# A change to a kernel

A Trainium2 kernel in raw Bass. Each change is traced through the code before it is run; then its result is given, and at the end why.

## The inputs

From the reference program:

~~~python
kernel_name = 'mk_adaln_d1_jaxref_r8_02c83b'
~~~

The reference program's inputs, by name, type and shape:

~~~text
L0_attn_x: float32 [2, 512, 512]
L0_attn_wq: float32 [512, 4096]
L0_attn_wk: float32 [512, 1024]
L0_attn_wv: float32 [512, 1024]
L0_attn_wo: float32 [4096, 512]
L0_ffn_w12: float32 [1024, 512]
L0_ffn_b12: float32 [1024]
L0_ffn_w3: float32 [512, 512]
L0_ffn_b3: float32 [512]
L0_c: float32 [2, 512]
L0_wmod: float32 [512, 3072]
~~~

## The kernel

This version passes the check below. Parts that the changes do not touch are left out, as marked.

~~~python
import concourse.bass as bass
from concourse import mybir
from contextlib import ExitStack
import numpy as np
B, T, HID = 2, 512, 512
H, KV, HD = 32, 8, 128
FF = 512
P = 128
TT = T // P
KC = HID // P
REP = H // KV
EPS = 1e-5
SCALE = 1.0 / float(np.sqrt(HD))
MASKED = -1.0e30
HIGHEST = 3.0e38
SLOTS = B * TT
ORDER = [0, 3, 1, 2]
QT = 4
W32 = P // QT
HALF = HD // 2
PLACES = [2, 4]
CHUNKS = {0: [(0, 1)], 1: [(0, 2)], 2: [(0, 2), (2, 3)], 3: [(0, 2), (2, 4)]}
CHUNKS_BEFORE = [sum(len(CHUNKS[ORDER[r]]) for r in range(s)) for s in range(TT + 1)]
# ... lines 24 to 30 stand in the diff
MOVES = 16 * QT
def adaln_block(nc, x, wq, wk, wv, wo, w12, b12, w3, b3, c, wmod, cos_t, sin_t, mask_t, ident_t, out):
    f32, f32r, i32 = mybir.dt.float32, mybir.dt.float32r, mybir.dt.int32
    ALU, ACT = mybir.AluOpType, mybir.ActivationFunctionType
    x_tiles = x.rearrange("b (i p) f -> p (b i) f", p=P)
    out_tiles = out.rearrange("b (i p) f -> p (b i) f", p=P)
    wq_v = wq.rearrange("(k p) n -> p k n", p=P)
    wk_v = wk.rearrange("(k p) n -> p k n", p=P)
    wv_v = wv.rearrange("(k p) n -> p k n", p=P)
    wo_v = wo.rearrange("(h p) n -> p h n", p=P)
    wmod_v = wmod.rearrange("(p k) n -> p k n", p=P)
    w12_v = w12.rearrange("(m p) k -> p m k", p=P)
    w3_v = w3.rearrange("(n p) m -> p n m", p=P)
    spread = nc.dram_tensor("spread_dram", (2, QT, W32, REP, T), f32).ap()
    f_dram = nc.dram_tensor("f_dram", (2, F_ROWS, P, HID), f32).ap()
    gates_dram = nc.dram_tensor("gates_dram", (2, B, HID), f32).ap()
    st = ExitStack()
    with st:
        def sb(name, shape, dt=f32):
            return st.enter_context(nc.sbuf_tensor(name, shape, dt))
        def over(name, shape, dt=f32):
            with nc.sbuf_tensor(name, shape, dt) as t:
                return t
        def sem(name):
            return st.enter_context(nc.semaphore(name))
# ... lines 56 to 59 left out
        acc = sb("acc", [P, B * TT, HID])
        hT = [sb(f"hT_{s}", [P, KC, B * T], f32r) for s in ("hi", "lo")]
        x4_e1 = over("x4_e1", [P, KC, HID])
        wq_hi_sb = sb("wq_hi_sb", [P, KC, REP * HD], f32r)
        wq_raw = over("wq_raw", [P, KC, REP * HD])
        wq_s = [wq_hi_sb, sb("wq_lo_sb", [P, KC, REP * HD], f32r)]
        x_ring = over("x_ring", [P, TT, HID])
# ... lines 67 to 73 left out
        wo_hi_sb = sb("wo_hi_sb", [P, REP, HID], f32r)
        wo_raw = over("wo_raw", [P, REP, HID])
        wo_s = [wo_hi_sb, sb("wo_lo_sb", [P, REP, HID], f32r)]
        y_tmp = over("y_tmp", [P, TT, HID])
        attn = [sb(f"attn_{s}", [P, 2, REP * P], f32r) for s in ("hi", "lo")]
        pT, pT_raw = [[None, None], [None, None]], [None, None]
        for par in range(2):
            shape = [P, REP, PLACES[par], P]
# ... lines 82 to 93 left out
        for half in range(2):
            for s in range(2):
# ... lines 96 to 98 left out
                qT[s][half] = sb(f"qT_{s}{half}", [P, T // W32, REP, W32], f32r)
# ... lines 100 to 131 left out
        wq_in = [sem(f"wq_in{h}") for h in range(REP)]
# ... lines 133 to 135 left out
        dve_chain, zeros_made = sem("dve_chain"), sem("zeros_made")
# ... lines 137 to 139 left out
        stats_made, moments_ready, norm_ready = sem("stats_made"), sem("moments_ready"), sem("norm_ready")
        x_normed, x_turned = sem("x_normed"), sem("x_turned")
        h_ready, h_hi, h_lo = ([sem(f"h_{s}{b}") for b in range(B)] for s in ("ready", "hi", "lo"))
        k_proj, q_proj, roped, rope_sum, rope_hi, rope_lo = (
            sem("k_proj"), sem("q_proj"), sem("roped"), sem("rope_sum"), sem("rope_hi"), sem("rope_lo"))
# ... lines 145 to 151 left out
        wo_made, wo_added = sem("wo_made"), sem("wo_added")
        w12_in, w3_in = [sem(f"w12_in{i}") for i in range(KC)], sem("w3_in")
        f_in, f_turned, f_hi, f_lo, f_out = sem("f_in"), sem("f_turned"), sem("f_hi"), sem("f_lo"), sem("f_out")
        gates_made, gates_out, gate_in = sem("gates_made"), sem("gates_out"), [sem(f"gate_in{a}") for a in range(3)]
        xr_in = [sem(f"xr_in{i}") for i in range(TT)]
        x_gated, x1_made, x1_normed, h2_turned, h2_ready, h2_hi, h2_lo = (
            sem("x_gated"), sem("x1_made"), sem("x1_normed"), sem("h2_turned"), sem("h2_ready"),
# ... lines 159 to 173 left out
        gate_w = [[gate_a0[:, :], sin_sb[:, :]], [gate_k[:, b, :] for b in range(B)]]
# ... lines 175 to 189 left out
        def need(eng, s, per, g, off):
            if isinstance(g, int):
                if per * g + off > 0:
                    eng.wait_ge(s, per * g + off)
            elif per + off > 0:
                eng.wait_ge(s, g * per + off)
            else:
                assert per * (KV - 2) + off <= 0
        def tile_of(s):
            return ORDER[s % TT]
        def width(s, t):
            return W32 * (QT * tile_of(s) + t + 1)
        def rope_q_at(s):
            return s + (s > 0) + (s > TT)
        def rope_k_at(s):
            return rope_q_at(s) + 1
        def chunks_to(s):
            return CHUNKS_UNIT * (s // TT) + CHUNKS_BEFORE[s % TT]
        def query_of(s):
            u = (s + 5) // 4
            return u // 2, u % 2, u % 2, (s + 5) % 4
        def rope_rows(n, dims):
            rows = rope_tmp[:, n % 2, 0, :]
            return rows if dims == 2 else rows.rearrange("p (t w) -> p t w", w=W32)
        def row_tile(n):
            return TT * (n // TT) + ORDER[n % TT]
        def w12_block(s, k, u):
            return w12T[s][:, (KC * u + k) * P:(KC * u + k + 1) * P]
        def w3_columns(s, m):
# ... lines 219 to 224 stand in the diff
            m = SLOTS * g + s
            return F_SLOTS.index(m) if m in F_SLOTS else None
        def slot_rows(par, t, n):
            return probs[par][:, :, :, t, :].rearrange("p a c s -> p (a c) s")[:, n[0]:n[1], :]
        def prob_rows(s, t):
            i, par = tile_of(s), s % 2
            first = QT * (PLACES[par] - 1 - i)
            return slot_rows(par, t, (first, first + QT * i + t + 1))
        block = st.enter_context(nc.Block())
        @block.sync
        def _(sp):
            def load_wmod(m, part=slice(0, KC), done=None):
                sp.dma_start(wmod_blocks[m][:, part, :],
                             wmod_v[:, part, m * HID:(m + 1) * HID]).then_inc(done or wmod_in[m], 16)
            def load_wmod_halves(m):
                load_wmod(m, slice(0, KC // 2), wmod_half_in[m])
                load_wmod(m, slice(KC // 2, KC))
            def load_wq(g, h):
                at = g * (REP * HD) + h * HD
                sp.dma_start(wq_raw[:, :, h * HD:(h + 1) * HD], wq_v[:, :, at:at + HD]).then_inc(wq_in[h], 16)
            def load_wk(g):
                sp.dma_start(wk_raw[:, :, :], wk_v[:, :, g * HD:(g + 1) * HD]).then_inc(wk_in, 16)
            def load_wv(g):
                sp.dma_start(wv_raw[:, :, :], wv_v[:, :, g * HD:(g + 1) * HD]).then_inc(wv_in, 16)
            def load_wo(g):
                sp.dma_start(wo_raw[:, :, :], wo_v[:, g * REP:(g + 1) * REP, :]).then_inc(wo_in, 16)
            def blocks_to_dram(g, s):
# ... lines 252 to 254 left out
                for h in range(REP):
# ... lines 256 to 264 left out
            for i in range(2):
                sp.dma_start(acc[:, 2 * i:2 * i + 2, :], x_tiles[:, 2 * i:2 * i + 2, :]).then_inc(x_in[i], 16)
            load_wmod_halves(0)
            load_wmod_halves(1)
            sp.dma_start(acc[:, TT:2 * TT, :], x_tiles[:, TT:2 * TT, :]).then_inc(x_in[2], 16)
# ... lines 270 to 296 left out
            def load_gate(a, b):
                sp.dma_start(gate_w[a][b], gates_dram[a, b:b + 1, :].to_broadcast([P, HID])).then_inc(gate_in[a + b * (1 - a) * 2], 16)
            def load_row(n):
                sp.dma_start(x_ring[:, n % TT, :], x_tiles[:, row_tile(n), :]).then_inc(xr_in[n % TT], 16)
            def group(g, first=False, last=False):
                for s in range(SLOTS):
# ... lines 303 to 306 left out
                    if fresh(v):
                        sp.wait_ge(q_proj, REP * (v - 1) + r + 1)
                        load_wq(UNITS[v][0], r)
                        if r == 1:
                            sp.wait_ge(k_proj, v)
                            load_wk(UNITS[v][0])
                        if r == 3:
                            sp.wait_ge(v_proj, v)
                            load_wv(UNITS[v][0])
                    if s == 2 and first:
                        sp.wait_ge(mod_made, 4)
                        load_wo(0)
                    if r == 3 and fresh(m // TT):
                        sp.wait_ge(wo_made, m - 3)
                        load_wo(UNITS[m // TT][0])
                    if g == KV - 2 and s == 0:
# ... lines 323 to 325 left out
                    if s == 1 and last:
                        sp.wait_ge(k_proj, B * KV)
                        for n in range(2):
                            load_row(n)
                    if s == 3 and last:
                        sp.wait_ge(roped, ROPE_GROUP * KV)
                        load_gate(0, 1)
                        sp.wait_ge(v_proj, B * KV)
                        for n in range(2, TT):
                            load_row(n)
                    if s == 4 and last:
                        for n in range(2):
                            load_w12(n)
                        sp.wait_ge(v_turned, B * KV)
                        sp.dma_start(b3_w, b3.rearrange("(a n) -> a n", a=1).to_broadcast([P, HID])).then_inc(b3_in, 16)
                    if s == 5 and last:
                        sp.wait_ge(scores_ready, QT * (SLOTS * KV - TT))
                        for b in range(B):
                            load_gate(1, b)
                        for n in range(2, KC):
                            load_w12(n)
                    if not (first and s == 0):
                        blocks_to_keys(g, s - 1)
                    blocks_to_dram(g, s)
                    if f_row_at(g, s + 1) is not None and r == 0:
                        load_f_rows(f_row_at(g, s + 1), m // TT + 1)
                    if f_row_at(g, s) is not None:
                        store_f_rows(f_row_at(g, s))
                    if g == 1 and s == 0:
                        for a in range(2):
                            sp.wait_ge(gates_made, a + 1)
                            for b in range(B):
                                sp.dma_start(gates_dram[a, b, :].rearrange("(k p) -> p k", p=P), gate[:, a * KC:(a + 1) * KC, b],
                                             allow_slow_non_contiguous=True).then_inc(gates_out, 16)
            group(0, first=True)
            for g in range(1, KV - 1):
                group(g)
            group(KV - 1, last=True)
            blocks_to_keys(KV - 1, SLOTS - 1)
            sp.wait_ge(scores_ready, QT * SLOTS * KV)
# ... lines 366 to 373 stand in the diff
                    sp.wait_ge(y_made_pool, POOL_SUMS.index(w - TT) + 1)
                else:
                    sp.wait_ge(y_made, w + 1 - sum(TT + i < w for i in POOL_SUMS))
                sp.dma_start(out_tiles[:, w, :], acc[:, w, :]).then_inc(y_stored, 16)
            sp.wait_ge(y_stored, 16 * B * TT)
        @block.tensor
        def _(pe):
            def product(dst, lhs, rhs, chunks, ready=None):
                todo = [(cc, a, b) for cc in chunks for a, b in PARTS]
                for k, (cc, a, b) in enumerate(todo):
                    if ready is not None and k % len(PARTS) == 0:
                        pe.wait_ge(ready, cc + 1)
                    last = pe.matmul(dst, lhs(a, cc), rhs(b, cc), start=(k == 0), stop=(k == len(todo) - 1))
                return last
            def modulation(m):
                pe.wait_ge(wmod_in[m], 16)
                for n in range(KC):
                    at = 2 * (KC * m + n)
                    for k in range(KC):
                        last = pe.matmul(o_bank[:, at:at + 2], wmod_blocks[m][:, k, n * P:(n + 1) * P],
                                         c_silu[:, :, k], start=(k == 0), stop=(k == KC - 1))
                last.then_inc(mod_made, 1)
            def project_k(b, ready=None):
                product(x_bank[:, :], lambda a, k: wk_s[a][:, k, :],
                        lambda a, k: hT[a][:, k, b * T:(b + 1) * T], range(KC), ready).then_inc(k_proj, 1)
# ... lines 399 to 408 left out
            def slot_query(g, s):
                v, h = (SLOTS * g + s + 5) // TT, (s + 5) % TT
                need(pe, roped, ROPE_GROUP, g, ROPE_FIRST + rope_q_at(s) - (1 if s % TT == 1 else 0))
                pe.wait_ge(wq_lo, REP * LOAD[v] + h + 1)
                project_q(q_bank[:, :], batch_of(v), h)
            def scores(g, s):
                b, i = s // TT, tile_of(s)
                if s % TT == 0:
                    need(pe, rope_lo, ROPE_GROUP, g, (ROPE_FIRST - 1) if s == 0 else ROPE_FIRST + rope_q_at(2) + 1)
# ... lines 418 to 435 left out
                last.then_inc(attn_done, 1)
            def project_out(g, s, dst=None):
                need(pe, attn_lo, SLOTS, g, s + 1)
                dst = dst or out_bank
                need(pe, wo_added, SLOTS, g, s)
                for h in range(REP):
                    if s % TT == 0:
                        pe.wait_ge(wo_lo, REP * LOAD[(SLOTS * g + s) // TT] + h + 1)
                    for a, bb in PARTS:
                        last = pe.matmul(dst[:, :], attn[a][:, s % 2, h * P:(h + 1) * P], wo_s[bb][:, h, :],
                                         start=(h == 0 and (a, bb) == PARTS[0]), stop=(h == REP - 1 and (a, bb) == PARTS[-1]))
                last.then_inc(wo_made, 1)
            def turn_f(u):
                pe.wait_ge(f_in, 16 * (u + 1))
                for k in range(KC):
                    last = pe.transpose(x_bank[:, k * P:(k + 1) * P], vT[:, k * P:(k + 1) * P], ident[:, :])
                last.then_inc(f_turned, 1)
            def group(g, first=False, last=False):
                for s in range(TT if last else SLOTS):
                    r = s % TT
                    scores(g, s)
                    if first and s == 1:
                        modulation(4)
                    if first and s == 2:
                        modulation(5)
# ... lines 461 to 467 stand in the diff
                        need(pe, wk_lo, 1, 0, 1 + LOAD[v])
                        need(pe, v_lo, 2, g, 1 + s // TT)
# ... lines 470 to 481 stand in the diff
                    if first and s == 3:
# ... lines 483 to 489 stand in the diff
                        need(pe, v_lo, 2, g, 2 + s // TT)
                        turn_f(u)
                    if s != 3 and not (first and s < 4):
                        project_out(g, s - 4)
            def last_unit():
                g = KV - 1
                scores(g, 4)
                attend(g, 1)
                project_out(g, 0)
                scores(g, 5)
                turn_x1(0, (0, 1))
                attend(g, 2)
                turn_x1(0, (2, 3))
                project_out(g, 1)
                scores(g, 6)
                attend(g, 3)
                project_out(g, 2)
                up(0, 0)
                scores(g, 7)
                attend(g, 4)
                project_out(g, 3)
                up(0, 1)
                attend(g, 5)
                up(0, 2)
                project_out(g, 4)
                attend(g, 6)
                project_out(g, 5)
                up(0, 3)
                attend(g, 7)
                project_out(g, 6)
                project_out(g, 7)
            def turn_x(b, chunks):
                for k in chunks:
                    if b == 1:
                        pe.wait_ge(h_ready[0], k + 1)
                    for i in range(TT):
                        last = pe.transpose(s_banks[k][:, i * P:(i + 1) * P],
                                            acc[:, TT * b + i, k * P:(k + 1) * P], ident[:, :])
# ... lines 528 to 565 left out
            pe.wait_ge(roped, 2)
# ... lines 567 to 572 left out
            pe.wait_ge(roped, 3)
# ... lines 574 to 577 left out
            pe.wait_ge(roped, 4)
# ... lines 579 to 581 left out
            group(0, first=True)
            for g in range(1, KV - 1):
                group(g)
            group(KV - 1, last=True)
            def turn_x1(b, chunks):
                pe.wait_ge(x1_normed, TT * (b + 1))
                for k in chunks:
# ... lines 589 to 592 left out
                    if b == 1 and k == 2:
                        pe.wait_ge(wo_added, SLOTS * KV)
# ... lines 595 to 597 left out
            def up(b, m):
# ... lines 599 to 605 left out
                if u == 2:
                    pe.wait_ge(rows_maxed, QT * SLOTS * KV)
# ... lines 608 to 641 left out
        def _(dve):
            chain = [0]
            def link(ins):
                chain[0] += 1
                ins.then_inc(dve_chain, 1)
                dve.wait_ge(dve_chain, chain[0])
            def rotate(src, ring):
                a, b = rope_tmp[:, ring, 0, :], rope_tmp[:, ring, 1, :]
                nc.vector.tensor_tensor(a, src[:, :], cos_sb[:, :], ALU.mult)
                nc.vector.tensor_tensor(b[0:HALF, :], src[HALF:HD, :], sin_sb[HALF:HD, :], ALU.mult)
                nc.vector.tensor_tensor(b[HALF:HD, :], src[0:HALF, :], sin_sb[0:HALF, :], ALU.mult).then_inc(roped, 1)
            def rotate_q(g, s):
                n = ROPE_FIRST + rope_q_at(s)
                need(dve, q_proj, SLOTS, g, s + 6)
                need(dve, rope_lo, ROPE_GROUP, g, n - 1)
                rotate(q_bank, n % 2)
            def rotate_k(g, s):
                n = ROPE_FIRST + rope_k_at(s)
                need(dve, k_proj, 2, g, 2 + s // TT)
                need(dve, rope_lo, ROPE_GROUP, g, n - 1)
                rotate(x_bank, n % 2)
            def maxima(g, s):
# ... lines 664 to 666 left out
                for t in range(QT):
                    need(dve, scores_ready, QT * SLOTS, g, QT * s + t + 1)
                    n = width(s, t)
                    nc.vector.tensor_tensor_reduce(
                        prob_rows(s, t), s_banks[t][:, 0:n].rearrange("p (j s) -> p j s", s=W32),
                        mask_sb[:, T - n:T].rearrange("p (j s) -> p j s", s=W32),
                        -SCALE, HIGHEST, ALU.add, ALU.min, neg_max[:, par, t:t + 1]).then_inc(rows_maxed, 1)
# ... lines 674 to 689 left out
            def v_low(g, b, off):
                need(dve, v_hi, 2, g, off)
                nc.vector.tensor_tensor(k_flat[1][:, b, :], x_bank[:, :], k_flat[0][:, b, :].bitcast(f32),
                                        ALU.subtract).then_inc(v_lo, 1)
            def add_out(g, s, first=False, src=None):
                w = TT * batch_of((SLOTS * g + s) // TT) + tile_of(s)
                src = src or out_bank
                need(dve, wo_made, SLOTS, g, s + 1)
                if first:
                    nc.vector.tensor_copy(acc[:, w, :], src[:, :]).then_inc(wo_added, 1)
                else:
                    nc.vector.tensor_tensor(acc[:, w, :], src[:, :], acc[:, w, :], ALU.add).then_inc(wo_added, 1)
            def group(g, first=False, last=False):
                for s in range(TT if last else SLOTS):
                    r = s % TT
                    maxima(g, s)
                    if first and s == 3:
                        read_modulation()
                    if not (first and s < 5):
                        add_out(g, s - 5, first=first or (g == 1 and s < 5))
                    invert(g, s)
                    if not (last and s == 3):
                        rotate_q(g, s)
                    turn_blocks(g, s)
                    if r == 0:
# ... lines 715 to 722 stand in the diff
                g = KV - 1
# ... lines 724 to 735 stand in the diff
                turn_blocks(g, 5)
                h2_low(0)
                h2_low(1)
                attn_low(g, 2)
                maxima(g, 6)
                add_out(g, 1)
                invert(g, 6)
                h2_low(2)
                h2_low(3)
                turn_blocks(g, 6)
                attn_low(g, 3)
                maxima(g, 7)
                add_out(g, 2)
                invert(g, 7)
                gate_up(0)
                turn_blocks(g, 7)
                attn_low(g, 4)
                add_out(g, 3)
                gate_up(1)
                attn_low(g, 5)
                add_out(g, 4)
                attn_low(g, 6)
                gate_up(2)
                add_out(g, 5)
                attn_low(g, 7)
                add_out(g, 6)
                x1_stats(4)
                x1_stats(5)
                add_out(g, 7)
                gate_up(3)
                x1_stats(6)
                x1_stats(7)
                norm_scale(1, B + 2)
                finish(0)
            def moments_of(b, done):
                dve.wait_ge(stats_made, TT * done)
                for w in range(TT * b, TT * (b + 1)):
                    last = nc.vector.bn_aggr(moments[:, w, :], stats[:, w, :])
                last.then_inc(moments_ready, 1)
                dve.wait_ge(moments_ready, done)
            def norm_scale(b, done):
                moments_of(b, done)
                w = slice(TT * b, TT * (b + 1))
                v, y, t = var_eps[:, w, :], rstd[:, w, :], newton[:, w, :]
                link(nc.vector.tensor_scalar(v, moments[:, w, 1:2], EPS, None, ALU.add))
                link(nc.vector.tensor_scalar(y.bitcast(i32), v.bitcast(i32), -0.5, float(0x5f3759df), ALU.mult, ALU.add))
                for _ in range(3):
                    link(nc.vector.tensor_tensor(t, y, y, ALU.mult))
                    link(nc.vector.scalar_tensor_tensor(out=t, in0=t, scalar=-0.5, in1=v, op0=ALU.mult, op1=ALU.mult))
# ... lines 785 to 790 stand in the diff
                                        f_hi_sb[:, :, :].rearrange("p k t -> p (k t)").bitcast(f32),
# ... lines 792 to 798 stand in the diff
                nc.vector.tensor_tensor(parts[1][at], src, parts[0][at].bitcast(f32), ALU.subtract).then_inc(done, 1)
            def h_low(k):
                low_part(hT, (slice(None), k, slice(T, 2 * T)), h_tmp[1][k], h_hi[1], k + 1, h_lo[1])
            nc.vector.memset(zeros, 0.0).then_inc(zeros_made, 1)
            dve.wait_ge(c_exped, 1)
            link(nc.vector.tensor_scalar(c_exp[:, :, :], c_exp[:, :, :], 1.0, None, ALU.add))
            link(nc.vector.reciprocal(c_silu[:, :, :], c_exp[:, :, :]))
            nc.vector.tensor_tensor(c_silu[:, :, :], c_silu[:, :, :], cT[:, :, :], ALU.mult).then_inc(c_ready, 1)
            def norm_x(b):
                for w in range(TT * b, TT * (b + 1)):
                    nc.vector.tensor_scalar(acc[:, w, :], acc[:, w, :], moments[:, w, 0:1], rstd[:, w, :],
                                            ALU.subtract, ALU.mult).then_inc(x_normed, 1)
            for w in range(TT):
                if w % 2 == 0:
                    dve.wait_ge(x_in[w // 2], 16)
                nc.vector.bn_stats(stats[:, w, :], acc[:, w, :]).then_inc(stats_made, 1)
            norm_scale(0, 1)
            norm_x(0)
            dve.wait_ge(x_in[2], 16)
            for w in range(TT, 2 * TT):
                nc.vector.bn_stats(stats[:, w, :], acc[:, w, :]).then_inc(stats_made, 1)
            dve.wait_ge(mod_made, 2)
            link(nc.vector.tensor_copy(mod[:, 0:2 * KC, :].rearrange("p m b -> p (m b)"), o_bank[:, 0:4 * KC]))
            nc.vector.tensor_scalar(one_plus[:, 0:KC, :], mod[:, KC:2 * KC, :], 1.0, None, ALU.add).then_inc(mod_ready, 1)
            for k in range(KC + 1):
# ... lines 824 to 837 left out
            norm_scale(1, 2)
# ... lines 839 to 852 left out
            def read_modulation():
                dve.wait_ge(mod_made, 6)
                link(nc.vector.tensor_copy(mod[:, 2 * KC:6 * KC, :].rearrange("p m b -> p (m b)"), o_bank[:, 4 * KC:12 * KC]))
                nc.vector.tensor_scalar(one_plus[:, KC:2 * KC, :], mod[:, 4 * KC:5 * KC, :], 1.0, None, ALU.add).then_inc(mod_read, 1)
            def gates():
                for a, m in enumerate((2, 5)):
# ... lines 859 to 861 left out
                    link(nc.vector.tensor_scalar(sign, src, 0.0, 2.0, ALU.is_ge, ALU.mult))
                    link(nc.vector.tensor_scalar(sign, sign, -1.0, None, ALU.add))
                    link(nc.vector.tensor_tensor(size, src, sign, ALU.mult))
                    link(nc.vector.tensor_scalar(size, size, 0.25, None, ALU.max))
                    nc.vector.tensor_tensor(size, size, sign, ALU.mult).then_inc(gates_made, 1)
            group(0, first=True)
            gates()
            group(1)
            for g in range(2, KV - 1):
                group(g)
            group(KV - 1, last=True)
# ... lines 873 to 876 left out
            def gate_up(u):
# ... lines 878 to 881 left out
                link(nc.vector.tensor_scalar(e, e, 1.0, None, ALU.add))
                link(nc.vector.reciprocal(y, e))
                link(nc.vector.scalar_tensor_tensor(out=e, in0=x1b[:, :], scalar=b12T[:, m:m + 1], in1=y,
                                                    op0=ALU.add, op1=ALU.mult))
                dve.wait_ge(up_made, 2 * (u + 1))
                nc.vector.scalar_tensor_tensor(out=y, in0=x2b[:, :], scalar=b12T[:, KC + m:KC + m + 1], in1=e,
                                               op0=ALU.add, op1=ALU.mult).then_inc(x4_made, 1)
            def finish(b):
                if b == 1:
                    dve.wait_ge(y_made, TT)
                for i in range(TT + 1):
                    if i < TT:
                        dve.wait_ge(down_made, TT * b + i + 1)
                        nc.vector.tensor_tensor(y_tmp[:, i, :], down_banks[i][:, :], gate_w[1][b], ALU.mult).then_inc(down_gated, 1)
                    if i >= 1 and (b == 0 or i - 1 not in POOL_SUMS):
# ... lines 897 to 899 left out
                        nc.vector.tensor_tensor(acc[:, w, :], acc[:, w, :], y_tmp[:, i - 1, :], ALU.add).then_inc(y_made, 1)
# ... lines 901 to 905 left out
        def _(act):
# ... lines 907 to 917 left out
            def wo_high(n, h):
                act.wait_ge(wo_in, 16 * (n + 1))
                split_hi(wo_s[0][:, h, :], wo_raw[:, h, :], wo_hi)
# ... lines 921 to 941 left out
            def rotated_high(g, n, dst):
                need(act, rope_sum, ROPE_GROUP, g, n + 1)
                split_hi(dst, rope_rows(n, len(dst.shape)), rope_hi)
            def q_high(g, s):
# ... lines 946 to 948 left out
                rotated_high(g, ROPE_FIRST + rope_q_at(s), qT[0][ring][:, :, h, :])
            def k_high(g, s):
                rotated_high(g, ROPE_FIRST + rope_k_at(s), kT[0][(s // TT + 1) % B][:, :])
# ... lines 952 to 971 left out
                if u > 0:
                    act.wait_ge(f_out, 32 * u)
                split_hi(f_hi_sb[:, :, :].rearrange("p k t -> p (k t)"), x_bank[:, :], f_hi)
            def norm_x1(b):
                act.wait_ge(norm_ready, B + b + 1)
                if b == 0:
                    act.wait_ge(rope_lo, ROPE_GROUP * KV)
                if b == 1:
                    act.wait_ge(h2_turned, KC)
                for w in range(TT * b, TT * (b + 1)):
                    nc.scalar.activation(xn2[:, w % TT, :], acc[:, w, :], ACT.Identity, bias=shift[:, w, :],
                                         scale=rstd[:, w, :]).then_inc(x1_normed, 1)
            def group(g, first=False, last=False):
                for s in range(TT if last else SLOTS):
                    r = s % TT
                    exponents(g, s)
                    q_high(g, s - 1)
                    if r == 1:
                        k_high(g, s - 1)
                    v = (SLOTS * g + s) // TT
                    if r == 0 and (s > 0 or not first) and (v == 1 or fresh(v - 1)):
                        for n in range(REP):
                            wo_high(LOAD[v - 1], n)
                    normalise(g, s)
                    if first and s == 3:
# ... lines 997 to 1010 stand in the diff
                    w = (SLOTS * g + s + SLOTS - 1) // TT
                    if fresh(w):
                        wq_high(LOAD[w], (s - 1) % TT)
                        if r == 2:
                            wk_high(LOAD[w])
                        if r == 0:
                            wv_high(LOAD[w])
# ... lines 1018 to 1025 stand in the diff
                norm_x1(0)
                exponents(g, 5)
                normalise(g, 5)
                modulate_x1(0, (0, 1))
                probs_high(g, 3)
                attn_high(g, 2)
                exponents(g, 6)
                modulate_x1(0, (2, 3))
                normalise(g, 6)
                probs_high(g, 4)
                attn_high(g, 3)
                exponents(g, 7)
                up_exp(0)
                normalise(g, 7)
                probs_high(g, 5)
                attn_high(g, 4)
                x4_high(0)
                for n in range(REP):
                    wo_high(LOAD[15], n)
                up_exp(1)
                probs_high(g, 6)
                attn_high(g, 5)
                x4_high(1)
                up_exp(2)
                probs_high(g, 7)
# ... lines 1051 to 1086 left out
            def modulate_x1(b, chunks):
                if b == 1:
                    act.wait_ge(wo_made, SLOTS * KV)
# ... lines 1090 to 1105 left out
            group(0, first=True)
            for g in range(1, KV - 1):
                group(g)
            group(KV - 1, last=True)
# ... lines 1110 to 1116 left out
        def _(pool):
            def split_lo(dst, src, hi, done):
                nc.gpsimd.tensor_tensor(dst, src, hi.bitcast(f32), ALU.subtract).then_inc(done, 1)
            def wq_low(n, h):
                pool.wait_ge(wq_hi, REP * n + h + 1)
# ... lines 1122 to 1129 left out
            def wo_low(n, h):
                pool.wait_ge(wo_hi, REP * n + h + 1)
                split_lo(wo_s[1][:, h, :], wo_raw[:, h, :], wo_s[0][:, h, :], wo_lo)
            def rotated_sum(g, n):
                a, b = rope_tmp[:, n % 2, 0, :], rope_tmp[:, n % 2, 1, :]
                need(pool, roped, ROPE_GROUP, g, n + 1)
                nc.gpsimd.tensor_tensor(a, a, b, ALU.add).then_inc(rope_sum, 1)
            def rotated_low(g, n, hi, lo):
                need(pool, rope_hi, ROPE_GROUP, g, n + 1)
                split_lo(lo, rope_rows(n, len(lo.shape)), hi, rope_lo)
            def q_low(g, s):
                _, ring, _, h = query_of(s)
                rotated_low(g, ROPE_FIRST + rope_q_at(s), qT[0][ring][:, :, h, :], qT[1][ring][:, :, h, :])
            def k_low(g, s):
                b = (s // TT + 1) % B
                rotated_low(g, ROPE_FIRST + rope_k_at(s), kT[0][b][:, :], kT[1][b][:, :])
            def probs_low(g, s):
                par, i = s % 2, tile_of(s)
                place = PLACES[par] - 1 - i
                for n, (lo, hi) in enumerate(CHUNKS[i]):
                    need(pool, pT_hi, 2 * CHUNKS_UNIT, g, chunks_to(s + SLOTS) - 2 * CHUNKS_UNIT + n + 1)
                    at = slice(place + lo, place + hi)
                    split_lo(pT[1][par][:, :, at, :], pT_raw[par][:, :, at, :], pT[0][par][:, :, at, :], pT_lo)
            def group(g, first=False, last=False):
                for s in range(TT if last else SLOTS):
                    r = s % TT
                    q_low(g, s - 1)
                    if r == 1:
                        k_low(g, s - 1)
                    v = (SLOTS * g + s) // TT
                    if r == 0 and (s > 0 or not first) and (v == 1 or fresh(v - 1)):
                        for n in range(REP):
                            wo_low(LOAD[v - 1], n)
                    if not (first and s < 2):
                        probs_low(g, s - 2)
                    if not (last and s == 3):
# ... lines 1166 to 1173 stand in the diff
                        if r == 2:
                            wk_low(LOAD[w])
                        if r == 0:
# ... lines 1177 to 1187 stand in the diff
                probs_low(g, 5)
                for n in range(REP):
                    wo_low(LOAD[15], n)
                x4_low(0)
                probs_low(g, 6)
                x4_low(1)
                probs_low(g, 7)
                first_residual(TT)
                x4_low(2)
                first_residual(TT + 1)
                first_residual(TT + 2)
                first_residual(TT + 3)
                x4_low(3)
                for w in range(TT):
                    add_bias(w)
                for k in range(KC):
                    h2_low(k)
                gate_bias(1)
                for w in range(TT):
# ... lines 1207 to 1216 stand in the diff
            wq_low(0, 0)
            wq_low(0, 1)
            rotated_sum(0, 0)
            wq_low(0, 2)
            rotated_low(0, 0, kT[0][0][:, :], kT[1][0][:, :])
            rotated_sum(0, 1)
            rotated_low(0, 1, qT[0][0][:, :, 0, :], qT[1][0][:, :, 0, :])
            wv_low(0)
            rotated_sum(0, 2)
            wq_low(0, 3)
            rotated_low(0, 2, qT[0][0][:, :, 1, :], qT[1][0][:, :, 1, :])
            for n in range(3, 5):
                rotated_sum(0, n)
                rotated_low(0, n, qT[0][0][:, :, n - 1, :], qT[1][0][:, :, n - 1, :])
            rotated_sum(0, 5)
            def h2_low(k):
                pool.wait_ge(h2_hi[1], k + 1)
                split_lo(h2T[1][1][:, k, :], h2_tmp[1][:, k, :], h2T[0][1][:, k, :], h2_lo[1])
            def x4_low(u):
                pool.wait_ge(x4_hi, u + 1)
                at = (u // TT, u % TT)
# ... lines 1238 to 1244 stand in the diff
                    pool.wait_ge(gate_b3, 1)
                nc.gpsimd.tensor_tensor(gate_b3_w[b], b3_w, gate_w[1][b], ALU.mult).then_inc(gate_b3, 1)
            def add_bias(w):
                pool.wait_ge(x1_normed, w + 1)
                pool.wait_ge(gate_b3, w // TT + 1)
                nc.gpsimd.tensor_tensor(acc[:, w, :], acc[:, w, :], gate_b3_w[w // TT], ALU.add).then_inc(x1_b3, 1)
            group(0, first=True)
            for g in range(1, KV - 1):
                group(g)
            group(KV - 1, last=True)
            last_unit()
            for u in range(TT, 2 * TT):
                x4_low(u)
            for i in POOL_SUMS:
                pool.wait_ge(down_gated, TT + i + 1)
                nc.gpsimd.tensor_tensor(acc[:, TT + i, :], acc[:, TT + i, :], y_tmp[:, i, :], ALU.add).then_inc(y_made_pool, 1)
def rope_tables():
    theta, factor, hi_ff, lo_ff, orig_max = 500000.0, 8.0, 4.0, 1.0, 1024
    inv = 1.0 / theta ** (np.arange(0, HD, 2, dtype=np.float64) / HD)
    wavelen = 2.0 * np.pi / inv
    smooth = (orig_max / wavelen - lo_ff) / (hi_ff - lo_ff)
    scaled = np.where(wavelen > orig_max / lo_ff, inv / factor, inv)
    mid = (wavelen <= orig_max / lo_ff) & (wavelen >= orig_max / hi_ff)
    scaled = np.where(mid, (1 - smooth) * inv / factor + smooth * inv, scaled).astype(np.float32)
    freqs = np.arange(T, dtype=np.float32)[:, None] * scaled[None, :]
# ... lines 1270 to 1272 left out
def causal_mask():
    mask = np.zeros((P, T), np.float32)
    mask[:, T - W32:] = np.tile(np.triu(np.full((W32, W32), MASKED, np.float32), 1), (REP, 1))
# ... lines 1276 to 1294 left out
~~~

## The check

Each version is built for the chip and then run in the instruction-level simulator with its race detector on. The run must end, and the outputs must be finite and agree with the reference within bounds. A version can fail by a data race, a semaphore race, a deadlock, NaN or inf, wrong values, a read of memory that it has not written, or a refusal by the build. The simulator fills memory that was never written with NaN and refuses most reads of bytes that still belong to an earlier tile.

## Change 1, to the kernel above

~~~diff
--- before.py
+++ after.py
@@ -24,7 +24,7 @@
 CHUNKS_UNIT = CHUNKS_BEFORE[TT]
 ROPE_FIRST = 6
 ROPE_GROUP = 10
-UNITS = [(u // B, u % B) for u in range(B * (KV - 2))] + [(g, b) for b in range(B) for g in range(KV - 2, KV)]
+UNITS = [(u // B, u % B) for u in range(B * (KV - 2))] + [(KV - 2, 0), (KV - 1, 0), (KV - 1, 1), (KV - 2, 1)]
 LOAD = [sum(UNITS[v][0] != UNITS[v - 1][0] for v in range(1, u + 1)) for u in range(len(UNITS))]
 F_ROWS = 3 * KC
 F_SLOTS = [SLOTS + 2 * u + 1 for u in range(F_ROWS)]
@@ -219,6 +219,8 @@
             return w3T[s].rearrange("p n (m c) -> p n m c", c=P)[:, :, m, :]
         def fresh(v):
             return 0 < v < len(UNITS) and LOAD[v] != LOAD[v - 1]
+        def makes_v(g, s):
+            return s == TT - 1 if g == KV - 1 else s % TT == 2
         def batch_of(v):
             return UNITS[v][1]
         def f_row_at(g, s):
@@ -366,8 +368,8 @@
             for part in range(2):
                 sp.dma_start(w3T[part].rearrange("p k t -> p (k t)").rearrange("p (n t) -> p n t", n=KC).bitcast(f32),
                              f_dram[part, 2 * KC:, :, :].rearrange("n p c -> p n c")).then_inc(w3_in, 16)
+            sp.wait_ge(norm_ready, B + 1)
             for n in range(TT, B * TT):
-                sp.wait_ge(x1_made, n - TT + 1)
                 load_row(n)
             for w in range(B * TT):
                 if w >= TT and w - TT in POOL_SUMS:
@@ -461,7 +463,7 @@
                         modulation(2)
                     if not (last and s == 3):
                         slot_query(g, s)
-                    if s == 3 and not first:
+                    if s == 3 and not first and not last:
                         project_out(g, s - 4)
                     u, v = f_row_at(g, s), (SLOTS * g + s) // TT + 1
                     if r == 0:
@@ -470,12 +472,14 @@
                         if f_row_at(g, s - 1) is not None:
                             pe.wait_ge(f_lo, f_row_at(g, s - 1) + 1)
                         project_k(batch_of(v), h_lo[1] if first and s == 0 else None)
-                    if r == 2:
+                    if makes_v(g, s):
                         need(pe, wv_lo, 1, 0, 1 + LOAD[v])
-                        need(pe, roped, ROPE_GROUP, g, ROPE_FIRST + rope_k_at(s - 2) + 1)
+                        need(pe, roped, ROPE_GROUP, g, ROPE_FIRST + rope_k_at(s - r) + 1)
                         if f_row_at(g, s - 1) is not None:
                             pe.wait_ge(f_lo, f_row_at(g, s - 1) + 1)
                         project_v(batch_of(v))
+                    if s == 3 and last:
+                        project_out(g, s - 4)
                     if r == 1 and u is not None:
                         need(pe, roped, ROPE_GROUP, g, ROPE_FIRST + rope_k_at(s - 1) + 1)
                         turn_f(u)
@@ -483,7 +487,7 @@
                         pe.wait_ge(mod_read, 1)
                     if not (first and s < 3):
                         attend(g, s - 3)
-                    if r == 2:
+                    if makes_v(g, s):
                         need(pe, v_copied, 2, g, 2 + s // TT)
                         turn_v()
                     if r == 3 and u is not None:
@@ -715,8 +719,16 @@
                         rotate_k(g, s)
                     if not (first and s < 3):
                         attn_low(g, s - 3)
-                    if r == 2:
+                    if makes_v(g, s):
                         v_low(g, (s // TT + 1) % B, 2 + s // TT)
+                    if last and s == 2:
+                        first_residual(0)
+                        x1_stats(0)
+                    if last and s == 3:
+                        first_residual(1)
+                        x1_stats(1)
+                        first_residual(2)
+                        x1_stats(2)
                     if f_row_at(g, s) is not None:
                         f_low(f_row_at(g, s))
             def last_unit():
@@ -724,12 +736,11 @@
                 maxima(g, 4)
                 add_out(g, -1)
                 invert(g, 4)
-                for n in range(TT - 1):
-                    x1_stats(n)
+                first_residual(TT - 1)
+                x1_stats(TT - 1)
                 turn_blocks(g, 4)
+                norm_scale(0, B + 1)
                 attn_low(g, 1)
-                x1_stats(TT - 1)
-                norm_scale(0, B + 1)
                 maxima(g, 5)
                 add_out(g, 0)
                 invert(g, 5)
@@ -785,6 +796,14 @@
                     link(nc.vector.scalar_tensor_tensor(out=y, in0=t, scalar=1.5, in1=y, op0=ALU.add, op1=ALU.mult))
                 nc.vector.scalar_tensor_tensor(out=shift[:, w, :], in0=moments[:, w, 0:1], scalar=-1.0, in1=y,
                                                op0=ALU.mult, op1=ALU.mult).then_inc(norm_ready, 1)
+            def first_residual(n):
+                w = row_tile(n)
+                if n == 0:
+                    dve.wait_ge(gate_in[0], 16)
+                dve.wait_ge(wo_added, SLOTS * KV - 3 * TT + n + 1)
+                link(nc.vector.tensor_tensor(acc[:, w, :], acc[:, w, :], gate_w[0][0], ALU.mult))
+                dve.wait_ge(xr_in[n], 16)
+                link(nc.vector.tensor_tensor(acc[:, w, :], acc[:, w, :], x_ring[:, n, :], ALU.add))
             def f_low(u):
                 dve.wait_ge(f_hi, u + 1)
                 nc.vector.tensor_tensor(f_lo_sb[:, :, :].rearrange("p k t -> p (k t)"), x_bank[:, :],
@@ -792,7 +811,8 @@
                                         ALU.subtract).then_inc(f_lo, 1)
             def x1_stats(n):
                 w = row_tile(n)
-                dve.wait_ge(x1_made, n + 1)
+                if n >= TT:
+                    dve.wait_ge(x1_made, n - TT + 1)
                 nc.vector.bn_stats(stats[:, w, :], acc[:, w, :]).then_inc(stats_made, 1)
             def low_part(parts, at, src, hi, count, done):
                 dve.wait_ge(hi, count)
@@ -997,14 +1017,14 @@
                         act.wait_ge(mod_made, 6)
                     if not (first and s < 2):
                         probs_high(g, s - 2)
-                    if r == 2:
+                    if makes_v(g, s):
                         stored = sum(f < SLOTS * g + s for f in F_SLOTS)
                         if stored:
                             act.wait_ge(f_out, 32 * stored)
                         v_copy(g, 2 + s // TT)
                     if not (first and s < 3):
                         attn_high(g, s - 3)
-                    if r == 2:
+                    if makes_v(g, s):
                         v_high(g, (s // TT + 1) % B, 2 + s // TT)
                     if f_row_at(g, s) is not None:
                         f_high(f_row_at(g, s))
@@ -1018,8 +1038,6 @@
             def last_unit():
                 g = KV - 1
                 exponents(g, 4)
-                for n in range(REP):
-                    wo_high(LOAD[14], n)
                 normalise(g, 4)
                 probs_high(g, 2)
                 attn_high(g, 1)
@@ -1166,8 +1184,6 @@
                         rotated_sum(g, ROPE_FIRST + rope_q_at(s))
                     if r == 0:
                         rotated_sum(g, ROPE_FIRST + rope_k_at(s))
-                    if last and s >= 2:
-                        first_residual(s - 2)
                     w = (SLOTS * g + s + SLOTS - 1) // TT
                     if fresh(w):
                         wq_low(LOAD[w], (s - 1) % TT)
@@ -1177,11 +1193,7 @@
                             wv_low(LOAD[w])
             def last_unit():
                 g = KV - 1
-                first_residual(2)
-                for n in range(REP):
-                    wo_low(LOAD[14], n)
                 probs_low(g, 2)
-                first_residual(3)
                 probs_low(g, 3)
                 probs_low(g, 4)
                 gate_bias(0)
@@ -1207,10 +1219,10 @@
                     add_bias(TT + w)
             def first_residual(n):
                 w = row_tile(n)
-                pool.wait_ge(wo_added, TT * UNITS.index((KV - 1, n // TT)) + n % TT + 1)
+                pool.wait_ge(wo_added, SLOTS * KV - B * TT + n + 1)
                 pool.wait_ge(gate_in[2 * (n // TT)], 16)
                 nc.gpsimd.tensor_tensor(acc[:, w, :], acc[:, w, :], gate_w[0][w // TT], ALU.mult).then_inc(x_gated, 1)
-                pool.wait_ge(x_gated, n + 1)
+                pool.wait_ge(x_gated, n - TT + 1)
                 pool.wait_ge(xr_in[n % TT], 16 * (n // TT + 1))
                 nc.gpsimd.tensor_tensor(acc[:, w, :], acc[:, w, :], x_ring[:, n % TT, :], ALU.add).then_inc(x1_made, 1)
             wk_low(0)
@@ -1238,7 +1250,7 @@
                 split_lo(x4[1][at[0]][:, at[1], :], x4_y[at[0]][:, at[1], :], x4[0][at[0]][:, at[1], :], x4_lo)
             def gate_bias(b):
                 if b == 0:
-                    pool.wait_ge(x1_made, TT)
+                    pool.wait_ge(norm_ready, B + 1)
                     pool.wait_ge(gate_in[1], 16 * B)
                     pool.wait_ge(b3_in, 16)
                 else:
~~~

### Trace

1. Hunks in order.
 - `UNITS`: the tail becomes (6,0),(7,0),(7,1),(6,1); this moves `LOAD`, `fresh` and every weight count.
 - `makes_v`: V projection at s=3 when g=7, else at s%4==2.
 - SP: loads of rows 4..7 into `x_ring` wait `norm_ready` 3 instead of `x1_made`.
 - PE: `project_out(g,-1)` of the last group goes behind `project_v`; the V steps use `makes_v` (`x_bank`, `v_proj`, `v_turned`).
 - DVE: `v_low` moves; new `first_residual(0..3)` on `acc`, `gate_w[0][0]`, `x_ring`; `norm_scale(0,3)` moves before `attn_low(g,1)`; `x1_stats` waits `x1_made` only for n>=4.
 - ACT: V copies move; `wo_high(LOAD[14])` goes.
 - Pool: `first_residual(0..3)` and `wo_low(LOAD[14])` go; counts on `wo_added` and `x_gated` change; `gate_bias(0)` waits `norm_ready` 3.

2. Unit table. Units 0..11 are unchanged, with LOAD 0,0,1,1,...,5,5. Units 12..15 had LOAD 6,7,8,9 and now have 6,7,7,8. `fresh(14)` is false and `fresh(15)` is true. Batches of units 12..15 stay 0,0,1,1. Each of the 16 (group, batch) pairs appears once, so the sum over heads is complete.

3. Does each weight count still match? For `wo`, the loads are one initial plus fresh units 2,4,6,8,10,12,13,15, nine in all. `wo_high(LOAD[15])` waits `wo_in` 16*9=144, exactly those nine. At g=7, s=0, v=14 and `fresh(13)` gives `wo_high(7)`. Unit 14's `project_out` waits `wo_lo` 4*7+h+1, up to 32, met by the same tiles that unit 13 used. Unit 15 waits up to 36, supplied by the retained `LOAD[15]` loops on ACT and Pool. The removed `LOAD[14]` loops would have split a load that no longer happens, so the pairs match.

4. Can the reload for unit 15 overwrite weights still used by unit 14? For `wo`, `sp.wait_ge(wo_made, m - 3)` with r=3 in unit 15 means 60, so all products of units 0..14 are done. `m` is defined in lines left out, but its other printed use, `m // TT`, agrees with the slot number. For `wq`, `REP * (v - 1) + r + 1` is 57..60, the queries of unit 14. For `wk`, `k_proj` 15 covers K of unit 14; for `wv`, `v_proj` 15 covers V of unit 14, made at g=6, s=6. The split on ACT and Pool uses w=(8g+s+7)//4: w=15 at slots 53..56, and index 8 is the ninth load. All consistent.

5. V for unit 15 at s=3. PE order: `scores(7,3)`, `project_v`, `project_out(7,-1)`, `attend(7,0)`, `turn_v`. `project_v` waits `wv_lo` 9 (Pool, g=7 s=0) and `roped` 70+6+rope_k_at(0)+1=78, the K rotation of s=0, so `x_bank` has been read. With r=3, `s - r` is 0 as needed. ACT: `v_copy` waits count 16, then `attn_high(7,0)`, then `v_high`; DVE: `attn_low(7,0)`, then `v_low(7,1,2)`. The parity is (0+1)%2=1, the buffer unit 13 used; its last `attend(7,-1)` ran at s=2, ahead of `turn_v`. `f_row_at` is None throughout g=7, since the last F slot is 31, so no other user of `x_bank` intervenes. The first use of unit 15's V is `attend(7,4)` in the last unit.

6. Does the moved `project_out(7,-1)` close a cycle? It needs `attn_lo` 56 (DVE, s=2) and `wo_added` 55, from `add_out(7,-2)` at DVE s=3, which needs `wo_made` 55 from PE s=2. DVE reaches that after `maxima(7,3)`, fed by `scores(7,3)`. No cycle there.

7. The new DVE residuals. `wo_added` targets are 64-12+n+1 = 53,54,55,56. DVE's own adds reach 52 at s=0, 53 at s=1, 54 at s=2, 55 at s=3 and 56 at `add_out(g,-1)`. n=0 sits at s=2, n=1,2 at s=3, n=3 after 56. Each wait is satisfiable, and covers the last `add_out` on that row, since unit 13 walks tiles 0,3,1,2 as `row_tile` does.

8. Do the row loads arrive without waiting on DVE itself? Rows 0,1: SP at s=1 after `k_proj` 16, from PE s=0. Rows 2,3: SP at s=3 after `roped` 80 and `v_proj` 16. Rotations before g=7 number 76, then q0,k0,q1,q2 give 80, the last in DVE s=2 before its `first_residual(0)`. `v_proj` 16 comes at PE s=3 before any wait on DVE's s=3 residuals. SP's blocked `blocks_to_keys(7,2)` feeds slot 2, attended only in the last unit; `attend(7,0)` uses the transfer done at SP s=1. `gate_in[0]` is filled by gate (0,0); its issue is in lines left out, yet Pool waited on that same semaphore for row 0.

9. Is `x_ring` safe? It overlays buffers in lines left out. The loads keep their `k_proj` and `v_proj` waits, and `v_proj` 16 still means the moved product has finished. Rows 4..7 overwrite what DVE reads; both operations are under `link`, which waits for completion, and `norm_ready` 3 follows row 3's link. Counts are norm_scale 1,2,3,4. DVE waits `xr_in[n]` 16, and the second +16 is issued only after `norm_ready` 3, so no mixed increment meets that wait.

10. Read after write on DVE. The Trainium skill's Vector engine page says the drain does not protect a same-engine dependency. Multiply, add and `bn_stats` on the same `acc` row are separated by `link` waits, so the warning is met. Operands are SBUF tiles over all partitions. `moments_of` waits `stats_made` 12: 8 plus four.

11. Pool remainder. n=4..7 wait 64-8+n+1 = 61..64, unit 15's adds. `x_gated` and `x1_made` now count 1..4, matching `n - TT + 1` on Pool and DVE. `gate_in[2]` is gate (0,1). `gate_bias(0)` on `norm_ready` 3 follows the last read of `gate_a0`.

12. Last unit cycles? `norm_ready` 3 needs `scores(7,4)`, `invert`, `turn_blocks(7,4)` and row 3. ACT supplies `normalise(g,4)` before `norm_x1(0)`; Pool's wait in `gate_bias(0)` lies behind `probs_low(4)`, which nothing in that chain needs. PE meets `turn_x1` after `scores(7,5)`. No loop. Its destination bank is left out; if it is `x_bank`, `v_low` precedes the normalisation on DVE and `x1_normed` follows it.

13. Weighing. No count or order in the printed lines fails. The riskiest new access is DVE's read of `x_ring` against the refill with rows 4..7; `sp.wait_ge(norm_ready, B + 1)` behind the `link` in `first_residual` closes it. The leftover risk is an overlay in unseen lines that leaned on Pool's old `x1_made`. The forecast is a pass.

Verdict before the run: it passes the check (chance of passing: 84 in 100).

### Result

The version passed the check.

## Why change 1 passed

A near version failed with a data race:

~~~text
RaceCondition: Single-core race (core 0)
READ(acc) without proper synchronization with prior op WRITE(acc) which is DVE instruction #1082, but this READ is only synchronized with DVE instructions through #1081.
Prior Instruction I-7373 : DVE TensorTensor wait:S[wo_made]>=56 out=[dt.float32@acc_set+1024:[[4096, 128], [1, 512]]] in=[dt.float32@out_bank_set:[[512, 128], [1, 512]], dt.float32@acc_set+1024:[[4096, 128], [1, 512]]] op=AluOpType.add  update:S[wo_added]++1
[cut]
~~~

From that version to this one:

~~~diff
--- before.py
+++ after.py
@@ -25,5 +25,5 @@
 ROPE_FIRST = 6
 ROPE_GROUP = 10
-UNITS = [(u // B, u % B) for u in range(B * (KV - 2))] + [(g, b) for b in range(B) for g in range(KV - 2, KV)]
+UNITS = [(u // B, u % B) for u in range(B * (KV - 2))] + [(KV - 2, 0), (KV - 1, 0), (KV - 1, 1), (KV - 2, 1)]
 LOAD = [sum(UNITS[v][0] != UNITS[v - 1][0] for v in range(1, u + 1)) for u in range(len(UNITS))]
 F_ROWS = 3 * KC
@@ -464,5 +464,5 @@
                     if not (last and s == 3):
                         slot_query(g, s)
-                    if s == 3 and not first:
+                    if s == 3 and not first and not last:
                         project_out(g, s - 4)
                     u, v = f_row_at(g, s), (SLOTS * g + s) // TT + 1
@@ -479,4 +479,6 @@
                             pe.wait_ge(f_lo, f_row_at(g, s - 1) + 1)
                         project_v(batch_of(v))
+                    if s == 3 and last:
+                        project_out(g, s - 4)
                     if r == 1 and u is not None:
                         need(pe, roped, ROPE_GROUP, g, ROPE_FIRST + rope_k_at(s - 1) + 1)
@@ -799,4 +801,5 @@
                 if n == 0:
                     dve.wait_ge(gate_in[0], 16)
+                dve.wait_ge(wo_added, SLOTS * KV - 3 * TT + n + 1)
                 link(nc.vector.tensor_tensor(acc[:, w, :], acc[:, w, :], gate_w[0][0], ALU.mult))
                 dve.wait_ge(xr_in[n], 16)
@@ -1036,6 +1039,4 @@
                 g = KV - 1
                 exponents(g, 4)
-                for n in range(REP):
-                    wo_high(LOAD[14], n)
                 normalise(g, 4)
                 probs_high(g, 2)
@@ -1193,6 +1194,4 @@
             def last_unit():
                 g = KV - 1
-                for n in range(REP):
-                    wo_low(LOAD[14], n)
                 probs_low(g, 2)
                 probs_low(g, 3)
@@ -1221,5 +1220,5 @@
             def first_residual(n):
                 w = row_tile(n)
-                pool.wait_ge(wo_added, TT * UNITS.index((KV - 1, n // TT)) + n % TT + 1)
+                pool.wait_ge(wo_added, SLOTS * KV - B * TT + n + 1)
                 pool.wait_ge(gate_in[2 * (n // TT)], 16)
                 nc.gpsimd.tensor_tensor(acc[:, w, :], acc[:, w, :], gate_w[0][w // TT], ALU.mult).then_inc(x_gated, 1)
~~~

The easiest break is the last residual of batch 0. `add_out(g, -1)` writes `acc` row 2 (ORDER[3] = 2) after `wo_made` 56. Soon after, on the same engine, `first_residual(TT - 1)` multiplies that row by the gate.

The line that holds is `dve.wait_ge(wo_added, SLOTS * KV - 3 * TT + n + 1)`: 64 - 12 + 3 + 1 = 56, the count which that very add raises. For n = 0, 1, 2 it gives 53, 54, 55, each the last add on its row.

The near version lacks this wait. Its message names I-7373, which waits `S[wo_made]>=56` and writes `acc_set+1024`, which is 2 * 512, so row 2. The reader was synchronized only through DVE instruction #1081, and the write is #1082. The reader is cut from the message; it is likely the gate multiply of `first_residual(3)`.

The rule comes from the message. The Vector engine page agrees that the drain does not make a same-engine read after write safe. It also reports that one intervening op removed the staleness in its measurements. The body of `invert(g, 4)` in between is left out, so harm from that pair on a chip is not run. In the kernel before the change, Pool did this work behind its own `wo_added` wait.

The trace in hindsight. The forecast was right. Step 7 decided it: targets 53 to 56 recount, and DVE's adds reach 54 at s=2, 55 at s=3 and 56 at `add_out(g, -1)`. Step 10 gave the same-engine reason for the links, but step 13 ranked the `x_ring` refill above the `acc` read that the near version broke.

Steps 4, 8, 9 and 12 leaned on left-out lines: the definition of `m`, the issue of gate (0,0), the overlay of `x_ring`, and the bank of `turn_x1`. The pass settles these for the simulator, not for the chip.

To carry over. When a step moves from another engine onto the engine that writes its operand, check that a completion wait for that write still stands before the first read, with the count recomputed for each row.
